# A change to a kernel

A Trainium2 kernel in raw Bass. Each change is traced through the code before it is run; then its result is given, and at the end why.

## The inputs

From the reference program:

~~~python
kernel_name = 'mk_decoder_preln_d2_seqx_r8_d6f03a'
~~~

The reference program's inputs, by name, type and shape:

~~~text
x: float32 [32, 56, 128]
ctx_1024: float32 [32, 1500, 128]
L0_attn_Wq: float32 [128, 128]
L0_attn_Wk: float32 [128, 128]
L0_attn_Wv: float32 [128, 128]
L0_attn_rel_table: float32 [255, 16]
L0_attn_gamma: float32 [128]
L0_attn_beta: float32 [128]
L0_xattn_Wq: float32 [128, 1024]
L0_xattn_bq: float32 [1024]
L0_xattn_Wk: float32 [128, 1024]
L0_xattn_bk: float32 [1024]
L0_xattn_Wv: float32 [128, 1024]
L0_xattn_bv: float32 [1024]
L0_xattn_Wo: float32 [1024, 128]
L0_xattn_bo: float32 [128]
L0_ffn_Wg: float32 [128, 8]
L0_ffn_W1: float32 [8, 128, 512]
L0_ffn_b1: float32 [8, 512]
L0_ffn_W2: float32 [8, 512, 128]
L0_ffn_b2: float32 [8, 128]
L1_attn_k1: float32 [16, 128]
L1_attn_k2: float32 [16, 128]
L1_attn_k3: float32 [16, 128]
L1_attn_a1: float32 [16, 64, 1]
L1_attn_a2: float32 [16, 64, 1]
L1_attn_b1: float32 [16, 64, 1]
L1_attn_b2: float32 [16, 64, 1]
L1_attn_c: float32 [16, 64, 1]
L1_attn_value_weight: float32 [16, 128, 64]
L1_attn_output_weight: float32 [16, 128, 64]
L1_xattn_Wq: float32 [128, 128]
L1_xattn_Wk: float32 [128, 128]
L1_xattn_Wv: float32 [128, 128]
L1_xattn_Wo: float32 [128, 128]
L1_ffn_shared_gate: float32 [256, 128]
L1_ffn_shared_up: float32 [256, 128]
L1_ffn_shared_down: float32 [128, 256]
L1_ffn_gate_w: float32 [8, 128, 256]
L1_ffn_up_w: float32 [8, 128, 256]
L1_ffn_down_w: float32 [8, 256, 128]
L1_ffn_router_w: float32 [8, 128]
L1_ffn_routing_bias: float32 [8]
~~~

## The kernel

This version passes the check below. Parts that the changes do not touch are left out, as marked.

~~~python
import numpy as np
import concourse.bass as bass
from contextlib import ExitStack
from concourse import mybir
ALU = mybir.AluOpType
ACT = mybir.ActivationFunctionType
F32 = mybir.dt.float32
BF16 = mybir.dt.bfloat16
F16 = mybir.dt.float16
AX = mybir.AxisListType.X
B, S, D, H = 32, 56, 128, 16
NT = 16
TP = NT * 128
SK = 1500
KT, NK = 125, 12
# ... lines 16 to 20 left out
    def wait_ge(self, sem, n):
        if self.had.get(id(sem), 0) < n:
            self.had[id(sem)] = n
            self.e.wait_ge(sem, n)
class Signal:
    def __init__(self, sem, base, step):
        self.sem, self.base, self.step = sem, base, step
# ... lines 28 to 35 left out
def decoder(nc, a, out):
    with ExitStack() as ctx:
# ... lines 38 to 40 left out
        def signal(name, total, step=1):
            if name not in sems:
                sems[name] = [ctx.enter_context(nc.semaphore(name)), 0]
            s = Signal(sems[name][0], sems[name][1], step)
            sems[name][1] += total * step
            return s
        ps = ctx.enter_context(nc.psum_tensor("ps", [128, 8, 512], F32))
        XR = sb("XR", [128, NT, D])
        ident = sb("ident", [128, 128])
# ... lines 50 to 57 left out
        def mem(n, dt=F32):
            w = n if dt == F32 else (n + 1) // 2
            place["used"] += w
            assert place["used"] <= ARENA_WORDS, place["used"]
            o = place["used"] - w if place["low"] else ARENA_WORDS - place["used"]
            v = ARENA[:, o:o + w]
            return v if dt == F32 else v.bitcast(dt)
# ... lines 65 to 114 left out
        free = [None] * 8
# ... lines 116 to 136 left out
        def l0_attn():
            wq, wk, wv = mem(128), mem(128), mem(128)
            gam, bet, hm, pm = mem(128), mem(128), mem(16), mem(128)
# ... lines 140 to 157 left out
            q_mm, k_mm, q_cp, k_cp = (signal(n, 4) for n in ("q_mm", "k_mm", "q_cp", "k_cp"))
            doubled, v_mm, v_cp = signal("doubled", 8), signal("v_mm", 8), signal("v_cp", 8)
            heads_p, heads_d, scored = signal("heads_p", 16), signal("heads_d", 16), signal("scored", 16)
            maxed, shifted, exped = signal("maxed", 16), signal("shifted", 16), signal("exped", 16)
# ... lines 162 to 171 left out
            def load(e, w):
# ... lines 173 to 180 left out
                for ap, f, lo, hi in rel_parts:
                    src = bass.AP(rt.tensor, (6 - ap) * 16 + 56 * (lo - 16 * ap), [[56, hi - lo], [112, 8], [1, 56]])
# ... lines 183 to 185 left out
            def pe(e, w):
# ... lines 187 to 209 left out
                for n in range(4):
                    bq, bk = 2 + 2 * (n % 2), 3 + 2 * (n % 2)
                    sl = slice(512 * n, 512 * n + 512)
# ... lines 213 to 387 left out
        def l0_xattn():
# ... lines 389 to 408 left out
            loads = [(wq, a[p + "Wq"]), (wk, a[p + "Wk"]), (wv, a[p + "Wv"]),
# ... lines 410 to 418 left out
            q_mm, k_mm, q_cp, k_cp = (signal(n, 32) for n in ("q_mm", "k_mm", "q_cp", "k_cp"))
            v_mm, v_cp, v_cpa = signal("v_mm", 64), signal("v_cp", 32), signal("v_cpa", 32)
            scored, maxed, shifted, exped = (signal(n, 16) for n in ("scored", "maxed", "shifted", "exped"))
# ... lines 422 to 448 left out
            def prep_dve(e, w):
                w.wait_ge(*xw_in(len(loads)))
                e.tensor_copy(mskb, msk).then_inc(consts.sem, 1)
                w.wait_ge(*id_in(1))
                e.tensor_copy(idb, ident[:, :]).then_inc(consts.sem, 1)
            def pe(e, w):
# ... lines 455 to 461 left out
                w.wait_ge(*xw_in(len(loads)))
# ... lines 463 to 468 left out
                for n in range(4):
                    w.wait_ge(*ln_out(16 + 4 * n + 4))
                    for c in range(8):
# ... lines 472 to 480 left out
                        e.matmul(ps[:, b1, 0:448], wk[:, 128 * c:128 * c + 128], ck[:, 8 * n:8 * n + 8, 0, :],
                                 start=True, stop=True).then_inc(k_mm.sem, 1)
# ... lines 483 to 490 left out
                    for ti in range(4 * n, 4 * n + 6):
                        t = ti
                        if t < 4 * n + 4:
# ... lines 494 to 506 left out
                            m.then_inc(scored.sem, 1)
# ... lines 508 to 540 left out
            def dve(e, w):
                def join(t):
                    w.wait_ge(*projected(t + 1))
                    e.tensor_tensor(XR[:, t, :], ps[:, 2, 0:128], XR[:, t, :], ALU.add).then_inc(joined.sem, 1)
                w.wait_ge(*xw_in(len(loads)))
                e.tensor_copy(bvr, bv.unsqueeze(2).broadcast_to([128, 8, 128])).then_inc(bv_wide.sem, 1)
                for n in range(4):
                    if n:
                        w.wait_ge(*applied(8 * n))
                    for c in range(8):
                        w.wait_ge(*q_mm(8 * n + c + 1))
                        e.tensor_scalar(qT[:, c, :], ps[:, bank_of["q", c], :], bq[:, c:c + 1], 0.125,
                                        ALU.add, ALU.mult).then_inc(q_cp.sem, 1)
# ... lines 554 to 559 left out
                    for ti in range(4 * n, 4 * n + 6):
                        t, i = ti, ti % 3
                        if t < 4 * n + 4:
                            sv = ps[:, 0:2, 0:448].rearrange("p r (c k) -> p r c k", c=8)
                            mxi = mx[:, 16 * i:16 * i + 16].rearrange("p (r c) -> p r c", r=2)
                            w.wait_ge(*scored(t + 1))
# ... lines 566 to 569 left out
                            e.tensor_tensor(E[:, i].rearrange("p (r c) k -> p r c k", r=2), sv,
                                            mxi.unsqueeze(3).broadcast_to([128, 2, 8, 56]),
                                            ALU.subtract).then_inc(shifted.sem, 1)
# ... lines 573 to 575 left out
                        if t < 4 * n + 4:
                            w.wait_ge(*exped(t + 1))
                            e.tensor_reduce(sm[:, 16 * i:16 * i + 16], E[:, i], AX, ALU.add).then_inc(summed.sem, 1)
# ... lines 579 to 598 left out
            def act(e, w):
                w.wait_ge(*xb_mm(1))
                e.copy(xb, ps[:, 2, 0:128]).then_inc(xb_cp.sem, 1)
                w.wait_ge(*keys_zero(1))
                w.wait_ge(*xw_in(len(loads)))
                for n in range(4):
                    if n:
                        w.wait_ge(*applied(8 * n))
                    for c in range(8):
                        w.wait_ge(*k_mm(8 * n + c + 1))
# ... lines 609 to 620 left out
                    for ti in range(4 * n, 4 * n + 6):
                        if ti < 4 * n + 4:
                            w.wait_ge(*shifted(ti + 1))
                            e.activation(E[:, ti % 3], E[:, ti % 3], ACT.Exp, bias=0.0, scale=1.0).then_inc(exped.sem, 1)
# ... lines 625 to 642 left out
            def pool(e, w):
                w.wait_ge(*xb_cp(1))
                def add(t):
                    w.wait_ge(*joined(t + 1))
                    e.tensor_tensor(XR[:, t, :], XR[:, t, :], xb, ALU.add).then_inc(added.sem, 1)
# ... lines 648 to 663 left out
        def top2(e, w, L, M, t1, t8, L2, rev, best, key):
# ... lines 665 to 667 left out
            for k in range(2):
# ... lines 669 to 679 left out
                if k == 0:
                    e.tensor_scalar(t8, M[0], -3e38, None, ALU.mult).then_inc(best.sem, 1)
                    w.wait_ge(*best(c + 1))
                    e.tensor_tensor(L2, t8, L, ALU.add).then_inc(best.sem, 1)
# ... lines 684 to 687 left out
        def experts(xT, ne, nchunk, up, down, hT, W, bias, gate, sg, weighted, chore, hidden_zero):
# ... lines 689 to 753 left out
            def dve(e, w):
                for k in range(len(jobs) + 1):
# ... lines 756 to 772 left out
                    for t in range(4):
# ... lines 774 to 777 left out
                        if weighted(x):
                            e.scalar_tensor_tensor(XR[:, tile, :], o, W[:, tile, x:x + 1], XR[:, tile, :],
                                                   ALU.mult, ALU.add).then_inc(summed.sem, 1)
                        else:
                            e.tensor_tensor(XR[:, tile, :], o, XR[:, tile, :], ALU.add).then_inc(summed.sem, 1)
# ... lines 783 to 793 left out
        def l0_ffn():
# ... lines 795 to 810 left out
            loads = [(wg, a[p + "Wg"]), (w1, a[p + "W1"].rearrange("e d f -> d e f")),
# ... lines 812 to 826 left out
            def load(e, w):
                for dst, src in loads:
                    e.dma_start(dst, src).then_inc(f0_in.sem, 16)
            def prep_pool(e, w):
                e.memset(oneb, 1.0).then_inc(ones_set.sem, 1)
            def prep_dve(e, w):
                w.wait_ge(*f0_in(len(loads)))
                e.tensor_copy(trib, tri).then_inc(tri_cast.sem, 1)
            def pe(e, w):
                w.wait_ge(*f0_in(len(loads)))
# ... lines 837 to 877 left out
            def dve(e, w):
# ... lines 879 to 884 left out
                e.tensor_tensor(G, L, b8(t2), ALU.subtract).then_inc(gates.sem, 1)
                w.wait_ge(*gate_exp(1))
                e.tensor_reduce(t2, G, AX, ALU.add).then_inc(gates.sem, 1)
# ... lines 888 to 901 left out
                e.tensor_tensor(K1, K1, K2, ALU.add).then_inc(kept.sem, 1)
                e.tensor_tensor(t8, M1, M2, ALU.add).then_inc(weigh.sem, 1)
# ... lines 904 to 906 left out
                e.tensor_reduce(t3, t8, AX, ALU.add).then_inc(weigh.sem, 1)
                w.wait_ge(*weigh(3))
                e.tensor_scalar(t3, t3, 1e-9, None, ALU.add).then_inc(weigh.sem, 1)
# ... lines 910 to 915 left out
                for n in range(4):
                    w.wait_ge(*b2_mm(n + 1))
                    e.tensor_tensor(XR[:, 4 * n:4 * n + 4, :], ps[:, 5 + n % 2, :].rearrange("p (t n) -> p t n", t=4),
                                    XR[:, 4 * n:4 * n + 4, :], ALU.add).then_inc(b2_add.sem, 1)
                w.wait_ge(*b2_add(4))
                x_dve(e, w)
            def act(e, w):
                w.wait_ge(*gates(2))
                e.activation(G, G, ACT.Exp, bias=0.0, scale=1.0).then_inc(gate_exp.sem, 1)
                for n in range(4):
                    w.wait_ge(*w_turn(n + 1))
                    e.copy(wT[0:8, 512 * n:512 * n + 512], ps[0:8, 3 + n % 2, :]).then_inc(w_cp.sem, 1)
# ... lines 928 to 933 left out
        def l1_attn():
# ... lines 935 to 951 left out
            loads = [(vw, a[p + "value_weight"]), (ow, a[p + "output_weight"]), (k3, a[p + "k123"]),
# ... lines 953 to 964 left out
            def load(e, w):
                for dst, src in loads:
                    e.dma_start(dst, src).then_inc(a1_in.sem, 16)
# ... lines 968 to 973 left out
            def chore_dve(e, w, i):
# ... lines 975 to 978 left out
                if part == 0:
                    w.wait_ge(*a1_in(len(loads)))
                    w.wait_ge(*a2_in(3 + 2 * r))
                    e.scalar_tensor_tensor(ar, A_, nv, ar, ALU.mult, ALU.add).then_inc(angle.sem, 1)
                    w.wait_ge(*angle(5 * r + 1))
                    e.tensor_scalar(ai, ar, 1.0 / TWO_PI, 12582912.0, ALU.mult, ALU.add).then_inc(angle.sem, 1)
                    w.wait_ge(*angle(5 * r + 2))
                    e.tensor_scalar(ai, ai, 12582912.0, None, ALU.subtract).then_inc(angle.sem, 1)
                elif part == 1:
                    w.wait_ge(*angle(5 * r + 3))
                    e.scalar_tensor_tensor(ar, ai, -6.28125, ar, ALU.mult, ALU.add).then_inc(angle.sem, 1)
                    w.wait_ge(*angle(5 * r + 4))
                    e.scalar_tensor_tensor(ar, ai, -(TWO_PI - 6.28125), ar, ALU.mult, ALU.add).then_inc(angle.sem, 1)
                    w.wait_ge(*angle(5 * r + 5))
                    e.tensor_scalar(ar, ar, 3.1415925, -3.1415925, ALU.min, ALU.max).then_inc(p2_clip.sem, 1)
                else:
# ... lines 995 to 997 left out
                    e.tensor_reduce(Pk, h16(ar), AX, ALU.add).then_inc(total.sem, 1)
# ... lines 999 to 1003 left out
            def pe(e, w):
                w.wait_ge(*a1_in(len(loads)))
# ... lines 1006 to 1046 left out
            def dve(e, w):
                w.wait_ge(*total(4))
                e.tensor_scalar(P2, P2, 20.0, -20.0, ALU.min, ALU.max).then_inc(p2_clip.sem, 1)
                for t in range(NT + 1):
                    if t < NT:
# ... lines 1052 to 1056 left out
                        e.tensor_tensor(zi[:, 0:16], ps[:, 2, 0:16], P1, ALU.add).then_inc(z_step.sem, 1)
# ... lines 1058 to 1071 left out
                        e.tensor_tensor(di, di, zi[:, 16:32], ALU.add).then_inc(d_step.sem, 1)
# ... lines 1073 to 1082 left out
                    if t:
                        w.wait_ge(*projected(t))
                        e.tensor_tensor(XR[:, t - 1, :], ps[:, 7, 0:128], XR[:, t - 1, :], ALU.add).then_inc(joined.sem, 1)
# ... lines 1086 to 1088 left out
            def act(e, w):
                w.wait_ge(*p2_clip(3))
                e.activation(P2, P2, ACT.Exp, bias=0.0, scale=1.0).then_inc(p2_exp.sem, 1)
                for t in range(NT + 1):
                    if t < NT:
# ... lines 1094 to 1099 left out
                        e.copy(Vs[:, t % 2, :].rearrange("p (b n) -> p b n", b=2), ps[:, 0:2, :]).then_inc(v_cp.sem, 1)
# ... lines 1101 to 1105 left out
                    for hf in range(2):
                        w.wait_ge(*turned(2 * u + hf + 1))
                        e.copy(OT[:, 4 * hf:4 * hf + 4, :], ps[:, 5 + hf, :].rearrange("p (c n) -> p c n", c=4)).then_inc(o_cp.sem, 1)
                    final_act(e, w, 4, u)
            def pool(e, w):
                for t in range(NT + 1):
                    if t < NT:
# ... lines 1113 to 1120 left out
                        w.wait_ge(*o2_mul(t + 1))
                        e.tensor_tensor(O[:, i, :], O[:, i, :], O2, ALU.add).then_inc(o_add.sem, 1)
                    if t:
                        ln_power(e, w, 4, t - 1)
            return Stage(load=load, chore_dve=chore_dve, chore_act=chore_act, pe=pe, dve=dve, act=act, pool=pool,
# ... lines 1126 to 1132 stand in the diff
            KS = mem(4 * 4 * SK, BF16).rearrange("p (i g k) -> p i g k", i=4, g=4)
            V = mem(3 * NK * 136).rearrange("p (i t g n) -> p i t g n", i=3, t=NK, g=8)
            T1, T2 = mem(2 * 500).rearrange("p (i k) -> p i k", i=2), mem(2 * 500).rearrange("p (i k) -> p i k", i=2)
            Kh, Kl = mem(SK, BF16), mem(SK, BF16)
            Q = XT[1]
# ... lines 1138 to 1151 stand in the diff
            YT = mem(2 * 128).rearrange("p (i n) -> p i n", i=2)
            xT = XT[0]
            p = "L1_xattn_"
# ... lines 1155 to 1175 stand in the diff
            projected, joined = signal("projected", NT), signal("joined", NT)
            def side(b):
                f = [[] for _ in range(NK)]
                first = b == 0
                if first:
                    for k in range(12):
# ... lines 1182 to 1205 stand in the diff
                    for ch in range(3):
                        yield from (("keys", b, ch), ("split", b, ch))
                    if b == 0:
                        yield ("mask", 0)
                        yield ("mask", 1)
                    if b < 2:
                        for q in range(3):
                            yield ("values", b, q)
                    if b == 1:
                        for k in range(12):
                            yield ("peak", 0, k)
                        yield ("shift", 0)
                yield from (("full", 0), ("mask", 2))
                for n in range(B * NK + LAG):
                    b, kt = divmod(n, NK)
                    if n < B * NK:
                        yield ("score", b, kt)
                    if n >= LAG:
                        yield ("apply", *divmod(n - LAG, NK))
                        if kt == LAG - 1:
# ... lines 1226 to 1232 stand in the diff
                    at[step] = 4 + 2 * turn
                    turn = 1 - turn
            def fetch(e, w, b):
                e.dma_start(C[:, b % 3, :], a["ctxT"][b]).then_inc(ctx_in[b % 3].sem, 16)
            def load(e, w):
                for dst, src in loads:
                    e.dma_start(dst, src).then_inc(c1_in.sem, 16)
                for b in range(3):
                    fetch(e, w, b)
            def chore_dve(e, w, i):
# ... lines 1243 to 1255 stand in the diff
                        w.wait_ge(*k_hi(3 * b + 3))
                        w.wait_ge(*k_lo(3 * b + 3))
# ... lines 1258 to 1265 stand in the diff
                        w.wait_ge(*k_mm(6 * b + 6))
                        w.wait_ge(*v_mm(3 * b + 3))
                        fetch(e, w, b + 3)
            def pe(e, w):
                w.wait_ge(*c1_in(len(loads)))
                for n in range(4):
                    sl = slice(512 * n, 512 * n + 512)
# ... lines 1273 to 1275 left out
                    e.matmul(ps[:, 0, :], wq, xT[:, sl], start=True, stop=True)
                    e.matmul(ps[:, 1, :], wqr, xT[:, sl], start=True, stop=True).then_inc(q_mm.sem, 1)
                    free[0] = free[1] = q_step(3 * n + 2)
                for step in order():
                    kind, b = step[:2]
                    b1 = at.get(step)
                    if kind == "keys":
                        ch = step[2]
                        w.wait_ge(*ctx_of(b))
                        for part, wt in enumerate((wk, wkr)):
# ... lines 1286 to 1292 stand in the diff
                        w.wait_ge(*free[b1])
                        for k in range(4):
                            kt = 4 * q + k
                            m = e.matmul(ps[0:KT, b1, 128 * k:128 * k + 128], C[:, b % 3, KT * kt:KT * kt + KT], wv,
                                         start=True, stop=True)
                        m.then_inc(v_mm.sem, 1)
                        free[b1] = v_cp(3 * b + q + 1)
                    elif kind == "peak":
                        g, ch = divmod(step[2], 3)
                        w.wait_ge(*ks_of(b))
# ... lines 1303 to 1320 stand in the diff
                        w.wait_ge(*ks_of(b))
                        w.wait_ge(*q_full(b + 1))
                        for h in range(2):
# ... lines 1324 to 1339 stand in the diff
                            w.wait_ge(*owned(b))
                        for x in range(8):
                            c, u = x % 4, x // 4
                            m = e.matmul(ps[32 * c:32 * c + 17, 3, 112 * u:112 * u + 112], V[0:KT, b % 3, kt, x, :],
                                         Pb[0:KT, n % NP_, 112 * x:112 * x + 112], start=(kt == 0 and u == 0),
                                         stop=(kt == NK - 1 and u == 1), skip_group_check=True)
                        m.then_inc(applied.sem, 1)
                        free[3] = owned(b + 1)
                    elif kind == "fold":
                        w.wait_ge(*owned(b + 1))
                        w.wait_ge(*free[b1])
                        for i in range(4):
                            m = e.transpose(ps[0:56, b1, 128 * i:128 * i + 128], Om[:, 56 * i:56 * i + 56], ident[:, :])
                        m.then_inc(o_mm.sem, 1)
                        free[b1] = o_div(b + 1)
                    elif kind == "turn":
                        w.wait_ge(*free[b1])
                        w.wait_ge(*o_div(b + 1))
                        e.transpose(ps[:, b1, 0:56], Y[0:56, :], ident[0:56, 0:56]).then_inc(o_t.sem, 1)
                        free[b1] = o_cp(b + 1)
                    elif kind == "out":
                        t = step[1]
                        w.wait_ge(*free[b1])
# ... lines 1363 to 1373 stand in the diff
                bc = lambda v: v.unsqueeze(1).broadcast_to([128, 8, 64])
                v8 = lambda v: v.rearrange("p (b s) -> p b s", b=8)
                for n in range(4):
                    sl = slice(512 * n, 512 * n + 512)
                    w.wait_ge(*q_mm(n + 1))
                    e.tensor_tensor(v8(Q[:, sl]), v8(ps[:, 0, :]), bc(cq), ALU.mult).then_inc(q_step.sem, 1)
# ... lines 1380 to 1383 left out
                    e.tensor_tensor(Q[:, sl], Q[:, sl], Qt, ALU.add).then_inc(q_step.sem, 1)
# ... lines 1385 to 1387 left out
                e.tensor_tensor(Ql, Q[:, :], Qh, ALU.subtract).then_inc(q_split.sem, 1)
                for step in order():
                    kind, b = step[:2]
                    b1 = at.get(step)
                    if kind == "keys":
                        ch = step[2]
                        n = 3 * b + ch
                        x, sl = n % 2, slice(500 * ch, 500 * ch + 500)
                        if n >= 2:
# ... lines 1397 to 1433 stand in the diff
                        if b:
                            w.wait_ge(*o_t(b))
                        w.wait_ge(*o_mm(b + 1))
                        e.reciprocal(R[0:56], v[:, :, :, :, 16]).then_inc(o_rc.sem, 1)
                        w.wait_ge(*o_rc(b + 1))
                        for j in range(2):
                            m = e.tensor_tensor(yv[:, :, :, j, :], v[:, :, j, :, 8 * j:8 * j + 8],
                                                R[0:56, :, j, :].unsqueeze(3).broadcast_to([56, 2, 4, 8]), ALU.mult)
                        m.then_inc(o_div.sem, 1)
                    elif kind == "out":
                        t = step[1]
                        w.wait_ge(*projected(t + 1))
                        e.tensor_tensor(XR[:, t, :], ps[:, b1, 0:128], XR[:, t, :], ALU.add).then_inc(joined.sem, 1)
                    elif kind == "norm":
                        t = step[1]
# ... lines 1449 to 1464 stand in the diff
                            w.wait_ge(*applied(NK * (b - 3) + 4 * q + 4))
                        w.wait_ge(*v_mm(3 * b + q + 1))
                        e.copy(V[0:KT, b % 3, 4 * q:4 * q + 4, :, 0:16],
                               ps[0:KT, b1, :].rearrange("p (k g n) -> p k g n", k=4, g=8)).then_inc(v_cp.sem, 1)
                    elif kind == "score":
                        kt = step[2]
                        n = NK * b + kt
                        if n >= NP_:
                            w.wait_ge(*applied(n - NP_ + 1))
                        for h in range(2):
                            w.wait_ge(*scored(2 * n + h + 1))
                            e.activation(Pb[0:KT, n % NP_, 448 * h:448 * h + 448], ps[0:KT, (2 * n + h) % 3, 0:448], ACT.Exp,
                                         bias=0.0, scale=1.0).then_inc(exped.sem, 1)
                    elif kind == "own":
# ... lines 1479 to 1481 left out
                        e.copy(Om, ps[:, 3, 0:224]).then_inc(owned.sem, 1)
                    elif kind == "turn":
                        t = b // 2
                        if t >= 2:
# ... lines 1486 to 1492 stand in the diff
                for step in order():
# ... lines 1494 to 1499 stand in the diff
                    elif kind == "split":
                        ch = step[2]
# ... lines 1502 to 1517 stand in the diff
                         end=lambda: [ln_t(96), ln_x(96), ln_out(96), ln_inv(96), joined(NT)])
        def l1_ffn():
            wr, rb = mem(8), mem(8)
            wg = mem(9 * 256).rearrange("p (e f) -> p e f", e=9)
# ... lines 1522 to 1530 left out
            loads = [(wr, a[p + "router_wT"]),
                     (rb, a[p + "routing_bias"].rearrange("(o n) -> o n", o=1).broadcast_to([128, 8])),
# ... lines 1533 to 1538 left out
            f1_in, hidden_zero = signal("f1_in", len(loads), 16), signal("hidden_zero", 1)
# ... lines 1540 to 1544 left out
            def load(e, w):
                for dst, src in loads:
                    e.dma_start(dst, src).then_inc(f1_in.sem, 16)
            def pe(e, w):
                w.wait_ge(*f1_in(len(loads)))
# ... lines 1550 to 1556 left out
            def dve(e, w):
                w.wait_ge(*f1_in(len(loads)))
                w.wait_ge(*routed(1))
                e.tensor_tensor(L, ps[:, 0, 0:128].rearrange("p (t e) -> p t e", t=NT),
                                rb.unsqueeze(1).broadcast_to([128, NT, 8]), ALU.add).then_inc(logits.sem, 1)
                w.wait_ge(*logit_exp(1))
                e.tensor_scalar(L, L, 1.0, None, ALU.add).then_inc(logits.sem, 1)
# ... lines 1564 to 1567 left out
                e.tensor_tensor(t8, M1, M2, ALU.add).then_inc(weigh.sem, 1)
# ... lines 1569 to 1571 left out
                e.tensor_reduce(t1, W, AX, ALU.add).then_inc(weigh.sem, 1)
# ... lines 1573 to 1575 left out
                e.tensor_tensor(W, W, t1.unsqueeze(2).broadcast_to([128, NT, 8]), ALU.mult).then_inc(weighed.sem, 1)
# ... lines 1577 to 1630 left out
        block.tensor(on_tensor)
        block.vector(on_vector)
        block.scalar(on_scalar)
        block.gpsimd(on_gpsimd)
def constants():
# ... lines 1636 to 1648 stand in the diff
    c["c_causal"] = np.tile(np.where(np.arange(56)[None, :] <= q[:, None], 0.0, -1e10), (1, 8)).astype(np.float32)
    same = (p[:, None] // 64 == p[None, :] // 64) & valid[:, None] & valid[None, :]
    c["c_tri"] = (same & (p[:, None] <= p[None, :])).astype(np.float32)
    c["c_tristrict"] = (valid[:, None] & (p[:, None] < p[None, :])).astype(np.float32)
    c["c_rev"] = np.tile(8.0 - np.arange(8), (128, 1)).astype(np.float32)
    c["c_n"] = np.where(valid, np.linspace(0.0, 1.0, 56, dtype=np.float32)[np.minimum(q, 55)], 0)[:, None].astype(np.float32)
    inv = (1.0 / np.float32(10000.0) ** (np.arange(0, 8, 2, dtype=np.float32) / 8)).astype(np.float32)
    fr = np.outer(np.arange(SK, dtype=np.float32), inv).astype(np.float32)
    emb = np.concatenate([fr, fr], -1)
    cos, sin = np.cos(emb).T, np.sin(emb).T
    sgn = np.where(np.arange(8) < 4, -1.0, 1.0)[:, None]
    c["c_cos"] = np.tile(cos, (16, 1)).astype(np.float32)
    c["c_sin"] = np.tile(sin * sgn, (16, 1)).astype(np.float32)
    sc = 1.0 / np.sqrt(8)
    c["c_cosq"] = np.ascontiguousarray(np.tile(cos[:, :64] * sc, (16, 1))).astype(np.float32)
    c["c_sinq"] = np.ascontiguousarray(np.tile(sin[:, :64] * sgn * sc, (16, 1))).astype(np.float32)
    return c
def kernel(**inputs):
    import numpy as _np
    import concourse.bacc as _bacc
    from concourse import mybir as _mybir
    from concourse.bass_utils import run_bass_kernel_spmd as _run
# ... lines 1671 to 1688 left out
    rot = _np.arange(128)
    rot = rot // 8 * 8 + (rot % 8 + 4) % 8
# ... lines 1691 to 1710 left out
~~~

## The check

Each version is built for the chip and then run in the instruction-level simulator with its race detector on. The run must end, and the outputs must be finite and agree with the reference within bounds. A version can fail by a data race, a semaphore race, a deadlock, NaN or inf, wrong values, a read of memory that it has not written, or a refusal by the build. The simulator fills memory that was never written with NaN and refuses most reads of bytes that still belong to an earlier tile.

## Change 1, to the kernel above

~~~diff
--- before.py
+++ after.py
@@ -1126,7 +1126,7 @@
                          end=lambda: [ln_t(80), ln_x(80), ln_out(80), ln_inv(80)])
         def l1_xattn():
             wq, wqr, wk, wkr, wv, wo = (mem(128) for _ in range(6))
-            hm, cm = mem(4), mem(8).rearrange("p (a j) -> p a j", a=2)
+            hm = mem(2)
             cos, sin = mem(SK), mem(SK)
             cq, sq = mem(64), mem(64)
             C = mem(3 * SK).rearrange("p (i k) -> p i k", i=3)
@@ -1138,14 +1138,14 @@
             Qt = mem(512)
             Qh, Ql = mem(TP, BF16), mem(TP, BF16)
             QS = mem(4 * TP, BF16).rearrange("p (g n) -> p g n", g=4)
-            Q0 = mem(2 * 896, BF16).rearrange("p (i g j s) -> p i g j s", i=2, g=4, j=4)
-            Q1 = mem(2 * 896, BF16).rearrange("p (i n) -> p i n", i=2)
+            Q0 = mem(2 * 448, BF16).rearrange("p (i g j s) -> p i g j s", i=2, g=4, j=2)
+            Q1 = mem(2 * 448, BF16).rearrange("p (i n) -> p i n", i=2)
             NP_ = 4
             Pb = mem(NP_ * 896).rearrange("p (i n) -> p i n", i=NP_)
             mxp = mem(8 * 3).rearrange("p (e c) -> p e c", e=8)
-            mx8, mxl = mem(8), mem(8)
+            mx8 = mem(8)
             mxh = mem(8, BF16)
-            MS = mem(8 * 128).rearrange("p (e n) -> p e n", e=8)
+            MS = mem(4 * 128).rearrange("p (g n) -> p g n", g=4)
             Om = mem(224)
             R = mem(16).rearrange("p (u j c) -> p u j c", u=2, j=2)
             Y = mem(128)
@@ -1155,21 +1155,21 @@
             LAG = 2
             loads = [(wq, a[p + "WqT"]), (wqr, a[p + "WqRT"]), (wk, a[p + "WkT"]), (wkr, a[p + "WkRT"]),
                      (wv, a[p + "WvT"]), (wo, a[p + "WoT"]),
-                     (hm, a["c_hmask1"]), (cm, a["c_pair"]), (cos, a["c_cos"]),
+                     (hm, a["c_own"]), (cos, a["c_cos"]),
                      (sin, a["c_sin"]), (cq, a["c_cosq"]), (sq, a["c_sinq"])]
-            c1_in, qs_in = signal("c1_in", len(loads), 16), signal("qs_in", 12, 16)
+            c1_in, qs_in = signal("c1_in", len(loads), 16), signal("qs_in", 24, 16)
             ctx_in = [signal("ctx_in%d" % i, (B + 2 - i) // 3, 16) for i in range(3)]
-            ks_in = [signal("ks_in%d" % i, 12 * (B // 4), 16) for i in range(4)]
+            ks_in = [signal("ks_in%d" % i, 24 * (B // 4), 16) for i in range(4)]
             ctx_of = lambda b: ctx_in[b % 3](b // 3 + 1)
-            ks_of = lambda b: ks_in[b % 4](12 * (b // 4) + 12)
-            blank = signal("blank", 4)
+            ks_of = lambda b: ks_in[b % 4](24 * (b // 4) + 24)
+            blank = signal("blank", 5)
             q_mm, q_step, q_split = signal("q_mm", 4), signal("q_step", 12), signal("q_split", 2)
             k_mm = signal("k_mm", 6 * B)
-            k_cos, k_sin, k_sum, k_hi, k_lo = (signal("k_" + n, 3 * B) for n in ("cos", "sin", "sum", "hi", "lo"))
+            k_cos, k_rot, k_sin, k_sum, k_hi, k_lo = (signal("k_" + n, 3 * B) for n in ("cos", "rot", "sin", "sum", "hi", "lo"))
             masked = signal("masked", B)
             v_mm, v_cp = signal("v_mm", 3 * B), signal("v_cp", 3 * B)
             peak_mm, peaked = signal("peak_mm", 12 * B), signal("peaked", 12 * B)
-            shift_step, shift_t, q_full = signal("shift_step", 5 * B), signal("shift_t", B), signal("q_full", B)
+            shift_step, shift_t, q_full = signal("shift_step", 4 * B), signal("shift_t", B), signal("q_full", B)
             scored, exped = signal("scored", 2 * NK * B), signal("exped", 2 * NK * B)
             applied, owned = signal("applied", NK * B), signal("owned", B)
             o_mm, o_rc, o_div, o_t, o_cp = (signal("o_" + n, B) for n in ("mm", "rc", "div", "t", "cp"))
@@ -1182,24 +1182,25 @@
                         f[k // 2].append(("peak", 1, k))
                 if b + 1 < B:
                     f[6 if first else 0].append(("shift", b + 1))
-                    f[7 if first else 2].append(("full", b + 1))
+                    f[7 if first else 3].append(("full", b + 1))
                 if b + 2 < B:
                     for k in range(12):
                         f[6 + k // 2 if first else k].append(("peak", b + 2, k))
                 if b + 3 < B:
                     f[8 if first else 4].append(("mask", b + 3))
                     for ch in range(3):
-                        f[1 + 2 * ch].append(("keys", b + 3, ch))
-                        f[2 + 2 * ch].append(("split", b + 3, ch))
+                        f[1 + 3 * ch].append(("keys", b + 3, ch))
+                        f[2 + 3 * ch].append(("split", b + 3, ch))
                 if b + 2 < B:
                     for q in range(3):
-                        f[7 + 2 * q - q // 2].append(("values", b + 2, q))
+                        f[2 + 3 * q].append(("values", b + 2, q))
                 if b >= 1:
                     f[3].append(("fold", b - 1))
                     f[5].append(("turn", b - 1))
                     if b % 2 == 0:
-                        f[7].append(("out", b // 2 - 1))
+                        f[8].append(("out", b // 2 - 1))
                         f[9].append(("norm", b // 2 - 1))
+                        f[11].append(("finish", b // 2 - 1))
                 return f
             def order():
                 for b in range(3):
@@ -1226,7 +1227,7 @@
                             yield ("own", b - 1)
                     if n < B * NK:
                         yield from side(b)[kt]
-                yield from (("fold", B - 1), ("turn", B - 1), ("out", NT - 1), ("norm", NT - 1))
+                yield from (("fold", B - 1), ("turn", B - 1), ("out", NT - 1), ("norm", NT - 1), ("finish", NT - 1))
             at, turn = {}, 0
             for step in order():
                 if step[0] in ("keys", "values", "peak", "full", "fold", "turn", "out"):
@@ -1243,13 +1244,14 @@
                 if i < 6:
                     e.memset(V[:, i // 2, 6 * (i % 2):6 * (i % 2) + 6], 1.0)
                 elif i < 14:
-                    j, g = divmod(i - 6, 2)
-                    e.memset(KS[96:128, j, 2 * g:2 * g + 2, :], 1.0)
+                    j, r = divmod(i - 6, 2)
+                    e.memset(KS[64 * r + 32:64 * r + 64, j], 1.0)
             def sp(e, w):
                 for s, src in enumerate((Qh, Ql, Qh)):
                     w.wait_ge(*q_split(s % 2 + 1))
-                    for g in range(4):
-                        e.dma_start(QS[32 * s:32 * s + 32, g, :], src[32 * g:32 * g + 32, :]).then_inc(qs_in.sem, 16)
+                    for x in range(8):
+                        r = 64 * (x // 4) + 16 * s
+                        e.dma_start(QS[r:r + 16, x % 4, :], src[16 * x:16 * x + 16, :]).then_inc(qs_in.sem, 16)
                 for step in order():
                     if step[0] == "split" and step[2] == 2:
                         b = step[1]
@@ -1258,8 +1260,9 @@
                         if b >= 4:
                             w.wait_ge(*scored(2 * NK * (b - 3)))
                         for s, src in enumerate((Kh, Kh, Kl)):
-                            for g in range(4):
-                                e.dma_start(KS[32 * s:32 * s + 32, b % 4, g, :], src[32 * g:32 * g + 32, :]) \
+                            for x in range(8):
+                                r = 64 * (x // 4) + 16 * s
+                                e.dma_start(KS[r:r + 16, b % 4, x % 4, :], src[16 * x:16 * x + 16, :]) \
                                     .then_inc(ks_in[b % 4].sem, 16)
                     elif step[0] == "values" and step[2] == 2 and step[1] + 3 < B:
                         b = step[1]
@@ -1286,7 +1289,7 @@
                             w.wait_ge(*free[b1 + part])
                             e.matmul(ps[:, b1 + part, 0:500], wt, C[:, b % 3, 500 * ch:500 * ch + 500],
                                      start=True, stop=True).then_inc(k_mm.sem, 1)
-                        free[b1], free[b1 + 1] = k_cos(3 * b + ch + 1), k_sin(3 * b + ch + 1)
+                        free[b1], free[b1 + 1] = k_cos(3 * b + ch + 1), k_rot(3 * b + ch + 1)
                     elif kind == "values":
                         q = step[2]
                         w.wait_ge(*ctx_of(b))
@@ -1303,18 +1306,19 @@
                         w.wait_ge(*masked(b + 1))
                         for h in range(2):
                             w.wait_ge(*free[b1 + h])
-                            m = e.matmul(ps[0:112, b1 + h, 0:500], Q0[:, b % 2, g, 2 * h:2 * h + 2, :],
-                                         KS[:, b % 4, g, 500 * ch:500 * ch + 500], start=True, stop=True)
+                        for h in range(2):
+                            r = slice(64 * h, 64 * h + 64)
+                            m = e.matmul(ps[0:112, b1 + h, 0:500], Q0[r, b % 2, g].rearrange("p j s -> p (j s)"),
+                                         KS[r, b % 4, g, 500 * ch:500 * ch + 500], start=True, stop=True)
                         m.then_inc(peak_mm.sem, 1)
                         free[b1] = free[b1 + 1] = peaked(12 * b + step[2] + 1)
                     elif kind == "full":
-                        w.wait_ge(*shift_step(5 * b + 5))
-                        for x in range(8):
-                            w.wait_ge(*free[b1 + x // 4])
-                            m = e.transpose(ps[:, b1 + x // 4, 112 * (x % 4):112 * (x % 4) + 112], MS[0:112, x, :],
-                                            ident[0:112, 0:112])
+                        w.wait_ge(*shift_step(4 * b + 4))
+                        w.wait_ge(*free[b1])
+                        for g in range(4):
+                            m = e.transpose(ps[:, b1, 112 * g:112 * g + 112], MS[0:112, g, :], ident[0:112, 0:112])
                         m.then_inc(shift_t.sem, 1)
-                        free[b1] = free[b1 + 1] = q_full(b + 1)
+                        free[b1] = q_full(b + 1)
                     elif kind == "score":
                         kt = step[2]
                         n = NK * b + kt
@@ -1324,16 +1328,19 @@
                             u = (2 * n + h) % 3
                             if free[u]:
                                 w.wait_ge(*free[u])
-                            for g in (2 * h, 2 * h + 1):
-                                m = e.matmul(ps[0:KT, u, 224 * (g % 2):224 * (g % 2) + 224],
-                                             KS[:, b % 4, g, KT * kt:KT * kt + KT], Q1[:, b % 2, 224 * g:224 * g + 224],
+                            free[u] = exped(2 * n + h + 1)
+                        for g in range(4):
+                            for h in range(2):
+                                r = slice(64 * h, 64 * h + 64)
+                                m = e.matmul(ps[0:KT, (2 * n + h) % 3, 112 * g:112 * g + 112],
+                                             KS[r, b % 4, g, KT * kt:KT * kt + KT], Q1[r, b % 2, 112 * g:112 * g + 112],
                                              start=True, stop=True)
-                            m.then_inc(scored.sem, 1)
-                            free[u] = exped(2 * n + h + 1)
+                                if g == 3:
+                                    m.then_inc(scored.sem, 1)
                     elif kind == "apply":
                         kt = step[2]
                         n = NK * b + kt
-                        w.wait_ge(*blank(4))
+                        w.wait_ge(*blank(5))
                         w.wait_ge(*v_cp(3 * b + kt // 4 + 1))
                         w.wait_ge(*exped(2 * n + 2))
                         if kt == 0 and b:
@@ -1363,11 +1370,12 @@
                         w.wait_ge(*o_cp(2 * t + 2))
                         e.matmul(ps[:, b1, 0:128], YT[:, t % 2, :], wo, start=True, stop=True).then_inc(projected.sem, 1)
                         free[b1] = joined(t + 1)
-                    elif kind == "norm":
+                    elif kind == "finish":
                         final_pe(e, w, 5, step[1], free)
             def dve(e, w):
                 w.wait_ge(*c1_in(len(loads)))
-                e.memset(QS[96:128], 0.0).then_inc(blank.sem, 1)
+                for r in (32, 96):
+                    e.memset(QS[r:r + 32], 0.0).then_inc(blank.sem, 1)
                 e.memset(MS, 0.0).then_inc(blank.sem, 1)
                 e.memset(YT, 0.0).then_inc(blank.sem, 1)
                 e.memset(ps[:, 3, 0:224], 0.0).then_inc(blank.sem, 1)
@@ -1397,37 +1405,32 @@
                             w.wait_ge(*k_lo(n - 1))
                         w.wait_ge(*k_mm(6 * b + 2 * ch + 1))
                         e.tensor_tensor(T1[:, x, :], ps[:, b1, 0:500], cos[:, sl], ALU.mult).then_inc(k_cos.sem, 1)
-                        w.wait_ge(*k_mm(6 * b + 2 * ch + 2))
-                        e.tensor_tensor(T2[:, x, :], ps[:, b1 + 1, 0:500], sin[:, sl], ALU.mult).then_inc(k_sin.sem, 1)
                     elif kind == "peak":
                         g, ch = divmod(step[2], 3)
                         if b:
-                            w.wait_ge(*shift_step(5 * (b - 1) + 1))
+                            w.wait_ge(*shift_step(4 * (b - 1) + 1))
                         w.wait_ge(*peak_mm(12 * b + step[2] + 1))
                         e.tensor_reduce(mxp[0:112, 2 * g:2 * g + 2, ch], ps[0:112, b1:b1 + 2, 0:500], AX, ALU.max) \
                             .then_inc(peaked.sem, 1)
                     elif kind == "shift":
                         w.wait_ge(*peaked(12 * b + 12))
                         e.tensor_reduce(mx8[0:112, :], mxp[0:112], AX, ALU.max, negate=True).then_inc(shift_step.sem, 1)
-                        w.wait_ge(*shift_step(5 * b + 1))
+                        w.wait_ge(*shift_step(4 * b + 1))
                         e.tensor_copy(mxh[0:112, :], mx8[0:112, :]).then_inc(shift_step.sem, 1)
-                        w.wait_ge(*shift_step(5 * b + 2))
-                        e.tensor_tensor(mxl[0:112, :], mx8[0:112, :], mxh[0:112, :], ALU.subtract).then_inc(shift_step.sem, 1)
                         if b:
                             w.wait_ge(*shift_t(b))
-                        w.wait_ge(*blank(4))
-                        for k, src in enumerate((mxh, mxl)):
-                            w.wait_ge(*shift_step(5 * b + 2 + k))
-                            e.tensor_tensor(MS[0:112, :, 96:128].rearrange("p (g a) (j x) -> p g a j x", g=4, j=4)[:, :, :, :, k],
-                                            src[0:112, :].rearrange("p (g a) -> p g a", g=4).unsqueeze(3).broadcast_to([112, 4, 2, 4]),
-                                            cm[0:112].unsqueeze(1).broadcast_to([112, 4, 2, 4]), ALU.mult).then_inc(shift_step.sem, 1)
+                        w.wait_ge(*shift_step(4 * b + 2))
+                        hi, lo = (MS[0:112].rearrange("p g (t r) -> p g t r", t=2)[:, :, :, 48 + k] for k in range(2))
+                        gt = lambda v: v[0:112, :].rearrange("p (g t) -> p g t", g=4)
+                        e.tensor_copy(hi, gt(mxh)).then_inc(shift_step.sem, 1)
+                        e.tensor_tensor(lo, gt(mx8), gt(mxh), ALU.subtract).then_inc(shift_step.sem, 1)
                     elif kind == "full":
                         if b >= 2:
                             w.wait_ge(*scored(2 * NK * (b - 1)))
                         w.wait_ge(*masked(b + 1))
                         w.wait_ge(*shift_t(b + 1))
-                        e.tensor_tensor(Q1[:, b % 2, :].rearrange("p (h n) -> p h n", h=2), ps[:, b1:b1 + 2, 0:448],
-                                        Q0[:, b % 2].rearrange("p (h g) j s -> p h (g j s)", h=2), ALU.add).then_inc(q_full.sem, 1)
+                        e.tensor_tensor(Q1[:, b % 2, :], ps[:, b1, 0:448], Q0[:, b % 2].rearrange("p g j s -> p (g j s)"),
+                                        ALU.add).then_inc(q_full.sem, 1)
                     elif kind == "fold":
                         v = ps[0:56, b1, :].rearrange("p (u j c r) -> p u j c r", u=2, j=2, c=4)
                         yv = Y[0:56, :].rearrange("p (u c j d) -> p u c j d", u=2, c=4, j=2)
@@ -1449,16 +1452,16 @@
                         w.wait_ge(*joined(t + 1))
                         final_dve(e, w, 5, t)
             def act(e, w):
-                w.wait_ge(*blank(4))
+                w.wait_ge(*blank(5))
                 for step in order():
                     kind, b = step[:2]
                     b1 = at.get(step)
-                    if kind == "split":
-                        ch = step[2]
-                        if b:
-                            w.wait_ge(*ks_of(b - 1))
-                        w.wait_ge(*k_sum(3 * b + ch + 1))
-                        e.copy(Kh[:, 500 * ch:500 * ch + 500], T1[:, (3 * b + ch) % 2, :]).then_inc(k_hi.sem, 1)
+                    if kind == "keys":
+                        n = 3 * b + step[2]
+                        if n >= 2:
+                            w.wait_ge(*k_sum(n - 1))
+                        w.wait_ge(*k_mm(2 * n + 2))
+                        e.copy(T2[:, n % 2, :], ps[:, b1 + 1, 0:500]).then_inc(k_rot.sem, 1)
                     elif kind == "values":
                         q = step[2]
                         if b >= 3:
@@ -1486,7 +1489,7 @@
                             w.wait_ge(*projected(t - 1))
                         w.wait_ge(*o_t(b + 1))
                         e.copy(YT[:, t % 2, 64 * (b % 2):64 * (b % 2) + 56], ps[:, b1, 0:56]).then_inc(o_cp.sem, 1)
-                    elif kind == "norm":
+                    elif kind == "finish":
                         w.wait_ge(*q_split(2))
                         final_act(e, w, 5, step[1])
             def pool(e, w):
@@ -1494,6 +1497,10 @@
                     kind, b = step[:2]
                     if kind == "keys":
                         n = 3 * b + step[2]
+                        w.wait_ge(*c1_in(len(loads)))
+                        w.wait_ge(*k_rot(n + 1))
+                        e.tensor_tensor(T2[:, n % 2, :], T2[:, n % 2, :], sin[:, 500 * step[2]:500 * step[2] + 500], ALU.mult) \
+                            .then_inc(k_sin.sem, 1)
                         w.wait_ge(*k_cos(n + 1))
                         w.wait_ge(*k_sin(n + 1))
                         e.tensor_tensor(T1[:, n % 2, :], T1[:, n % 2, :], T2[:, n % 2, :], ALU.add).then_inc(k_sum.sem, 1)
@@ -1502,16 +1509,18 @@
                         sl = slice(500 * ch, 500 * ch + 500)
                         if b:
                             w.wait_ge(*ks_of(b - 1))
+                        w.wait_ge(*k_sum(3 * b + ch + 1))
+                        e.tensor_copy(Kh[:, sl], T1[:, (3 * b + ch) % 2, :]).then_inc(k_hi.sem, 1)
                         w.wait_ge(*k_hi(3 * b + ch + 1))
                         e.tensor_tensor(Kl[:, sl], T1[:, (3 * b + ch) % 2, :], Kh[:, sl], ALU.subtract).then_inc(k_lo.sem, 1)
                     elif kind == "mask":
                         w.wait_ge(*c1_in(len(loads)))
-                        w.wait_ge(*blank(4))
-                        w.wait_ge(*qs_in(12))
+                        w.wait_ge(*blank(5))
+                        w.wait_ge(*qs_in(24))
                         if b >= 2:
                             w.wait_ge(*q_full(b - 1))
-                        e.tensor_tensor(Q0[:, b % 2], QS[:, :, 64 * b:64 * b + 56].unsqueeze(2).broadcast_to([128, 4, 4, 56]),
-                                        hm.unsqueeze(1).unsqueeze(3).broadcast_to([128, 4, 4, 56]), ALU.mult).then_inc(masked.sem, 1)
+                        e.tensor_tensor(Q0[:, b % 2], QS[:, :, 64 * b:64 * b + 56].unsqueeze(2).broadcast_to([128, 4, 2, 56]),
+                                        hm.unsqueeze(1).unsqueeze(3).broadcast_to([128, 4, 2, 56]), ALU.mult).then_inc(masked.sem, 1)
                     elif kind == "norm":
                         ln_power(e, w, 5, step[1])
             return Stage(load=load, chore_dve=chore_dve, sp=sp, pe=pe, dve=dve, act=act, pool=pool,
@@ -1636,13 +1645,10 @@
     c = {}
     c["c_ident"] = np.eye(128, dtype=np.float32)
     p = np.arange(128)
-    own = (p[:, None] % 32) // 8 == np.arange(4)[None, :]
     c["c_head"] = ((p[:, None] // 8 == np.arange(16)[None, :]) * 128.0 ** -0.5).astype(np.float32)
     c["c_par2"] = ((p[:, None] >= 56) == np.arange(2)[None, :]).astype(np.float32)
     c["c_parity"] = ((p[:, None] >= 56) == (p[None, :] // 8 % 2)).astype(np.float32)
-    c["c_hmask1"] = own.astype(np.float32)
-    f = (p >= 56).astype(int)
-    c["c_pair"] = np.stack([(2 * jp + f)[:, None] == np.arange(4) for jp in range(2)], 1).astype(np.float32)
+    c["c_own"] = ((p[:, None] % 16) // 8 == np.arange(2)[None, :]).astype(np.float32)
     q = p % 64
     valid = q < 56
     c["c_valid"] = valid.astype(np.float32)[:, None]
~~~

### Trace

1. Hunks in order.
   - `hm` becomes `mem(2)` and `cm` goes.
   - `Q0`/`Q1` halve to 448 columns per slot; `mxl` goes; `MS` becomes [128, 4, 128].
   - Loads take `c_own`. `qs_in` is 24, `ks_in` is 24 per block, `blank` is 5, `k_rot` is new, and `shift_step` is 4 per block.
   - `side`: full, keys, split, values and out move; `finish` is added.
   - The KS memset covers rows 32..63 and 96..127. The SP scatter uses 16-row pieces.
   - PE: keys free, peak, full, score and finish. DVE: blank, keys, shift and full. ACT: the rotated copy replaces split. Pool: sine multiply, Kh copy and mask.
   - `constants` swaps `c_hmask1` and `c_pair` for `c_own`.

2. Does the new row layout hold the same product? For piece x, `r = 64 * (x // 4) + 16 * s`, slot `x % 4`.
   - x=0 gives rows 0, 16, 32 in slot 0. x=5 gives rows 64, 80, 96 in slot 1. x=7 gives rows 64, 80, 96 in slot 3.
   - QS holds Qh, Ql, Qh and KS holds Kh, Kh, Kl, so a 64-row contraction gives QhKh + QlKh + QhKl plus rows 48..63.
   - There KS is 1.0 from the memset and QS is 0.0, so peak gets zero from them.
   - `c_own` uses `(p % 16) // 8`, the head within a 16-row piece. The mask is consistent.

3. Do the memsets now collide with DMA rows? KS rows 32..47 and 96..111 are memset by the DVE chore and then written by the s=2 DMA; previously they were disjoint.
   - SP waits `k_hi(3 * b + 3)`, from Pool after `k_sum`, which follows `k_cos`, a DVE instruction queued after the chores.
   - For QS, rows 32..47 are memset at the head of `dve`, and SP waits `q_split`, incremented by DVE later.
   - Does a later DVE increment cover an earlier DVE write? The Trainium skill's TensorE page calls this queue strict FIFO. The printed fold also hangs both Y writes on the last one's `m.then_inc(o_div.sem, 1)`. The DMA lands second.

4. The counts.
   - `blank`: two QS memsets, MS, YT and bank 3 make 5, and the three waits name 5.
   - `qs_in`: 3 × 8 = 24. `ks_in`: 3 × 8 = 24 per block, and `ks_of(5)` asks for 48 on semaphore 1.
   - Block b+4's DMAs wait `scored(2 * NK * (b - 3))` in its own numbering, after PE passed `ks_of` for the old block. No two batches on one semaphore overlap.

5. Peak: two matmuls with K=64 at partitions 0 and 64, into banks b1 and b1+1.
   - Row tiles may run together, and the PSUM page forbids different row tiles in one bank; here the banks differ.
   - Both `free` waits come before the pair. lhsT is [64, 112] and rhs [64, 500], so 112 × 500 fp32 fits a bank.
   - One increment on the later matmul covers both, since matmuls complete in program order.

6. Score: banks `(2 * n + h) % 3`.
   - n=0: h=0 in bank 0, h=1 in bank 1. n=1: banks 2 and 0. n=2: banks 1 and 2.
   - At n=1, bank 0 passes from row tile 0 to row tile 1; can they meet? `w.wait_ge(*free[u])` waits `exped(1)`, and the exp needed `scored(1)`, so row tile 0 is finished.
   - In one n the four g of a given h share bank and row tile, in disjoint columns, each a complete group, so cleared bits harm nothing.
   - Increments at g=3 fall h=0 first, then h=1, matching `scored(2 * n + h + 1)`. A read of bank h=0 while PE writes the other bank is legal.
   - Column 112g of half h becomes Pb column 448h + 112g = 112x with x = 4h + g, and apply reads V's x. Head order agrees.

7. Shift. mxp index 2g+h comes from bank h.
   - `hi` is MS[0:112, g, 64t+48], `lo` column 64t+49, and `gt` reads index 2g+t. Shapes are [112, 4, 2] on both sides.
   - After transpose, row 64t+48 at column 112g+q carries the negated maximum for half t, against KS rows of 1.0.
   - Steps: reduce +1, mxh +2, hi +3, lo +4; PE waits `shift_step(4 * b + 4)`.

8. The removed `blank(4)` wait before DVE writes MS: is the memset ordered?
   - Mask on Pool waits `blank(5)`, PE peak waits `masked`, and DVE peak waits `peak_mm`. The first shift comes after these.
   - Next block's overwrite of mxh follows the PE `full` wait on step 4 and a later `peak_mm`: full(b+1) is at trip 3, the last peak(b+2) at trip 11.

9. Full: four transposes of [112, 128] give 448 columns in one bank. Q1 and Q0 slots are 4 × 2 × 56 = 448. The DVE sum has one PSUM input. `free[b1]` alone is updated; b1+1 keeps its earlier owner.

10. Key rotation.
   - PE counts two per chunk, so `6b + 2ch + 2 = 2n + 2`. ACT copies b1+1 into T2 then, while DVE reads b1; the banks differ.
   - For n=2 ACT waits `k_sum(1)`, after Pool's last read of T2 slot 0. Pool waits `k_rot(n + 1)` and `c1_in`, multiplies by sin in SBUF, then waits its own `k_sin`.
   - DVE's reuse of T1 waits `k_lo(n - 1)`, and `k_lo` follows `k_hi`, both Pool reads.
   - Kh reuse waits `ks_of(b - 1)`. The removed ACT waits went with its Kh write.

11. Schedule.
   - Largest list index is 11 for 12 trips. Keys at 1, 4, 7 precede splits at 2, 5, 8.
   - Mask b+3 at trip 4 waits `q_full(b + 2)`, meaning full(b+1) at trip 3; in block 0 it is trip 8 after trip 7.
   - Values(b+2) at trip 2 waits `applied(12 * (b - 1) + 4)`, already issued. Values q=2 at trip 8 is ahead of the next use.
   - Context for keys(b+3) is fetched at values(b, 2), two blocks back. Every printed wait points to an earlier step.

12. Does splitting `norm` from `finish` lock? PE and ACT act at trip 11, DVE and Pool at trip 9.
   - If `final_dve` needed this tile's PE or ACT output, DVE would stall before the peaks PE waits for. The helper bodies are left out.
   - The names ending the stage (`ln_inv`, `ln_x`, `ln_t`, `ln_out`) suit a flow from Pool power to DVE to transpose to copy, which within one tile does not run backwards. The last tile also gets a `finish`.

13. `own`, `f`, `cm` and `mxl` have no printed remaining use. Space shrinks. One semaphore is added; the total cannot be formed.

14. Nothing found fails on the printed lines. The riskiest new access is the s=2 DMA onto freshly memset QS and KS rows, closed by `w.wait_ge(*q_split(s % 2 + 1))` and the `k_hi` wait behind in-order DVE work. The unseen `final_*` helpers are the residual doubt. The forecast is a pass.

Verdict before the run: it passes the check (chance of passing: 83 in 100).

### Result

The version passed the check. It also gave the right result on a Trainium2 chip.

## Why change 1 passed

A near version failed with a semaphore race:

~~~text
SemaphoreRace: Pool (I-23676) waits for semaphore $199 qs_in >= 192, which can be met by SP (I-133) (incremented it to 16), SP (I-134) (incremented it to 32), SP (I-135) (incremented it to 48), SP (I-136) (incremented it to 64), SP (I-137) (incremented it to 80), SP (I-138) (incremented it to 96), SP (I-139) (incremented it to 112), SP (I-140) (incremented it to 128), SP (I-142) (incremented it to 144), SP (I-143) (incremented it to 160), SP (I-144) (incremented it to 176), SP (I-145) (incremented it to 192) and also by SP (I-146) (incremented it to 208), SP (I-147) (incremented it to 224), SP (I-148) (incremented it to 240), SP (I-149) (incremented it to 256), SP (I-150) (incremented it to  [cut]
~~~

From that version to this one:

~~~diff
--- before.py
+++ after.py
@@ -1517,5 +1517,5 @@
                         w.wait_ge(*c1_in(len(loads)))
                         w.wait_ge(*blank(5))
-                        w.wait_ge(*qs_in(12))
+                        w.wait_ge(*qs_in(24))
                         if b >= 2:
                             w.wait_ge(*q_full(b - 1))
~~~

The easiest break is the count that guards QS. SP now scatters each of the three sources in eight 16-row pieces, `for x in range(8)`, so `qs_in` receives 3 × 8 = 24 increments of 16, or 384. Pool's mask multiply reads QS on all 128 partitions, so it must wait for all of them; `w.wait_ge(*qs_in(24))` does.

The near version differs only in `qs_in(12)`, the old 3 × 4 total, which is the 192 in the message. The message lists I-133 to I-140 and I-142 to I-145: twelve increments, matching the eight s=0 pieces and four of the s=1 pieces. It then lists I-146 onward, which can equally supply the count. So 192 does not say which pieces have landed, and the third source, which is the second copy of Qh, may be absent.

The rule comes from the message and is backed by the Trainium skill's DMA page: transfers finish independently, and only the full count means that all data landed. At 384 nothing is left over, so no other set of increments can meet the wait. No chip run of the near version is shown; on a chip Pool could likely read QS rows too early.

The trace in hindsight. The forecast was right. Step 4 came closest: it counted `qs_in` as 3 × 8 = 24, but never set that total against Pool's `qs_in(24)`, the wait on which the near version failed. Step 14 named the s=2 DMA onto memset rows as riskiest instead. Recounted: 24 × 16 = 384 for `qs_in`, 48 for `ks_of(5)`, and trips 1, 4, 7 before 2, 5, 8.

Step 12 rested on the left-out `final_*` helpers and guessed their direction from signal names; the completed run settles that the norm/finish split does not lock. Step 13 could not form the semaphore total; the build settles it. Step 3 took the chores' place in the DVE queue from partly unseen lines; the race detector accepted the order, and the chip's right result agrees.

To carry over. When a change splits a DMA scatter into more transfers on one semaphore, recount the increments and compare the new total with every wait that guards the destination, including waits on other engines far from the loop.
